# A change to a kernel

A Trainium2 kernel in Tile for eight cores. Each change is traced through the code before it is run; then its result is given, and at the end why.

## The inputs

From the reference program:

~~~python
kernel_name = 'mk_seq_postln_d1_jaxref_r8_c4c50a'
~~~

The reference program's inputs, by name, type and shape, before any split over the cores:

~~~text
L0_attn_x: bfloat16 [2, 1024, 256]
L0_attn_w_aq: bfloat16 [4, 4, 256, 128]
L0_attn_w_ak: bfloat16 [4, 256, 128]
L0_attn_w_av: bfloat16 [4, 256, 128]
L0_attn_w_ao: bfloat16 [4, 4, 128, 256]
L0_ffn_gate_w: bfloat16 [256, 64]
L0_ffn_bias: bfloat16 [64]
L0_ffn_w_gate: bfloat16 [64, 256, 96]
L0_ffn_w_up: bfloat16 [64, 256, 96]
L0_ffn_w_down: bfloat16 [64, 96, 256]
L0_ffn_ws_gate: bfloat16 [256, 96]
L0_ffn_ws_up: bfloat16 [256, 96]
L0_ffn_ws_down: bfloat16 [96, 256]
~~~

## The kernel

This version passes the check below.

~~~python
from contextlib import ExitStack
import numpy as np
import ml_dtypes
from concourse import mybir, bass
from concourse.kernels.custom_comms import mesh
F32 = mybir.dt.float32
F16 = mybir.dt.float16
BF = mybir.dt.bfloat16
A = mybir.AluOpType
AF = mybir.ActivationFunctionType
AX = mybir.AxisListType
G8 = [list(range(8))]
ET = mybir.EngineType
SCALE = float(128.0 ** -0.5)
def input_shard_spec():
    all3 = ("core_a", "core_b", "hbm")
    grp = ("core_b", "hbm")
    return {
        "L0_attn_x": ("core_a", None, None),
        "L0_attn_w_aq": (grp, None, None, None),
        "L0_attn_w_ak": (grp, None, None),
        "L0_attn_w_av": (grp, None, None),
        "L0_attn_w_ao": (grp, None, None, None),
        "L0_ffn_w_gate": (all3, None, None),
        "L0_ffn_w_up": (all3, None, None),
        "L0_ffn_w_down": (all3, None, None),
    }
def _bc(ap, d, n):
    shp = list(ap.shape)
    shp[d] = n
    return ap.broadcast_to(shp)
def _constants():
    bf = ml_dtypes.bfloat16
    pos = np.arange(1024, dtype=np.float32)[:, None]
    fr = np.power(np.float32(10000.0), -np.arange(64, dtype=np.float32) / np.float32(64))[None, :]
    ang = (pos * fr.astype(np.float32)).astype(np.float32)
    cos = np.cos(ang).astype(np.float32).T
    sin = np.sin(ang).astype(np.float32).T
    c = {}
    cs = np.stack([np.concatenate([cos, cos], 0), np.concatenate([-sin, sin], 0)], 1)
    c["cs0"] = np.ascontiguousarray(cs[:, :, 0:256]).reshape(128, 512)
    c["cs1"] = np.ascontiguousarray(cs[:, :, 256:512]).reshape(128, 512)
    c["cs2"] = np.ascontiguousarray(cs[:, :, 512:768]).reshape(128, 512)
    c["cs3"] = np.ascontiguousarray(cs[:, :, 768:1024]).reshape(128, 512)
    c["idf"] = np.eye(128, dtype=np.float32)
    c["idb"] = np.concatenate([np.eye(128), 0.25 * np.eye(128)], 1).astype(bf)
    k = np.arange(128)[:, None]
    m = np.arange(128)[None, :]
    c["tri"] = np.concatenate([k < m, k == m, np.ones((128, 128), bool)], 1).astype(np.float16)
    c["iota"] = np.tile(np.tile(np.arange(48) - 2047, 8)[None, :], (128, 1)).astype(np.float16)
    r = np.arange(8)
    p = np.arange(128)
    own = np.arange(2)[None, :, None] * 1024 + p[None, None, :] * 8 + r[:, None, None]
    c["own"] = np.tile(own.reshape(8, 1, 256), (1, 128, 1)).astype(np.float16)
    tid = np.arange(2)[None, None, :] * 1024 + p[:, None, None] * 8 + r[None, :, None]
    c["tid"] = tid.reshape(128, 16).astype(np.float16)
    sl = np.arange(3)[None, :] * 128 + p[:, None]
    c["sel8"] = (sl[:, :, None] // 48 == np.arange(8)).astype(np.float32).reshape(128, 24)
    return c
def _segments():
    out, j = [], 0
    for c in range(3):
        for e in range(8):
            a, b = max(e * 48, c * 128), min(e * 48 + 48, c * 128 + 128)
            if a < b:
                out.append((c, j, e, a - c * 128, b - a, a))
                j += 1
    return out
def _moe(tc, nc, sb, wk, outs, d):
    idh, hz = d["idh"], d["hz"]
    rr, gw, biasf, mhalf, idb, idf, tri, iota, tid, sel8, own = (d[k] for k in "rr gw biasf mhalf idb idf tri iota tid sel8 own".split())
    wsg, wsu, wsd, weg, weu, wed = (d[k] for k in "wsg wsu wsd weg weu wed".split())
    V, G, S, T = nc.vector, nc.gpsimd, nc.scalar, nc.tensor
    with tc.sbuf_pool(name="mo", bufs=1) as mo, tc.psum_pool(name="ps2", bufs=1) as ps, ExitStack() as es:
        es.enter_context(tc.manual_schedule(engines={ET.PE, ET.DVE, ET.Activation}))
        def psT(name, shape=(128, 512), dt=F32):
            return ps.tile(list(shape), dt, name=name, tag="T", bufs=2)
        def psG(name, shape=(128, 512), dt=F32):
            return ps.tile(list(shape), dt, name=name, tag="G", bufs=3)
        def psY(name, shape=(128, 512), dt=F32):
            return ps.tile(list(shape), dt, name=name, tag="Y", bufs=2)
        wps = ps.tile([128, 512], F32, name="wps")
        idr = idb
        def warm(n):
            for _ in range(n):
                T.matmul(wps[:], idr, wed_w, start=True, stop=True)
        wed_w = weg[:].rearrange("p e k f -> p (e k f)")[:, 0:512]
        z = sb.tile([128, 2, 256], F32, name="z")
        za = sb.tile([128, 2, 256], F32, name="za")
        zb = sb.tile([128, 256], F32, name="zb")
        V.tensor_tensor(out=za[:, 0, :], in0=rr[:, 0, :], in1=rr[:, 1, :], op=A.add)
        G.tensor_tensor(out=zb[:], in0=rr[:, 6, :], in1=rr[:, 7, :], op=A.add)
        V.tensor_tensor(out=za[:, 1, :], in0=rr[:, 4, :], in1=rr[:, 5, :], op=A.add)
        V.tensor_tensor(out=z[:, 0, :], in0=rr[:, 2, :], in1=rr[:, 3, :], op=A.add)
        V.tensor_tensor(out=z[:, 0, :], in0=z[:, 0, :], in1=za[:, 0, :], op=A.add)
        def stats(zt, b, tag):
            st = wk.tile([128, nc.vector.BN_STATS_DIM], F32, name="st")
            mv = sb.tile([128, nc.vector.BN_AGGR_DIM], F32, name="mv" + tag)
            ve = wk.tile([128, 1], F32, name="ve")
            rstd = sb.tile([128, 1], F32, name="rstd" + tag)
            V.bn_stats(out=st[:], in_=zt)
            V.bn_aggr(out=mv[:], in_=st[:])
            V.tensor_scalar(out=ve[:], in0=mv[:, 1:2], scalar1=1e-5, scalar2=None, op0=A.add)
            G.tensor_tensor(out=rstd[:], in0=ve[:], in1=mhalf[:, 0:1], op=A.pow)
            return mv, rstd
        zT = sb.tile([128, 2, 2, 128], F32, name="zT")
        mvs = [stats(z[:, 0, :], 0, "a0")]
        V.tensor_tensor(out=z[:, 1, :], in0=zb[:], in1=za[:, 1, :], op=A.add)
        mvs.append(stats(z[:, 1, :], 1, "a1"))
        for b in range(2):
            pt = psT("zt", (128, 256))
            for k in range(2):
                T.transpose(pt[:, k * 128:(k + 1) * 128], z[:, b, k * 128:(k + 1) * 128], idf[:])
            S.copy(out=zT[:, b, :, :].rearrange("p k t -> p (k t)"), in_=pt[:])
        lgs = []
        for b in range(2):
            lg = psY("lg")
            for k in range(2):
                T.matmul(lg[:, 0:64], zT[:, b, k, :], gw[:, k, :], start=(k == 0), stop=(k == 1))
            lgs.append(lg)
        warm(8)
        sc = sb.tile([128, 2, 64], F32, name="sc")
        for b in range(2):
            S.activation(out=sc[:, b, :], in_=lgs[b][:, 0:64], func=AF.Sigmoid, scale=mvs[b][1][:])
        sil = wk.tile([128, 1], F32, name="sil")
        S.activation(out=sil[:], in_=mhalf[:, 0:1], func=AF.Silu)
        x1h = sb.tile([128, 2, 256], F16, name="x1h")
        for b in range(2):
            V.tensor_scalar(out=x1h[:, b, :], in0=z[:, b, :], scalar1=mvs[b][0][:, 0:1], scalar2=mvs[b][1][:], op0=A.subtract, op1=A.mult)
        xaw = mo.tile([128, 8, 2, 265], F16, name="xaw")
        mesh.tile_mesh_allgather_device(tc, xaw[:, :, :, 0:256], x1h[:], "R p b m -> S p R b m", replica_groups=G8, stream="x")
        sbt = sb.tile([128, 2, 64], F32, name="sbt")
        V.tensor_tensor(out=sbt[:], in0=sc[:], in1=_bc(biasf[:].unsqueeze(1), 1, 2), op=A.add)
        g8 = sb.tile([128, 16, 8], F32, name="g8")
        sbg = sbt[:].rearrange("p b (g e) -> p (b g) e", g=8)
        for g in range(16):
            V.max(out=g8[:, g, :], in_=sbg[:, g, :])
        gs = sb.tile([128, 2, 8], F32, name="gs")
        V.tensor_tensor(out=gs[:].rearrange("p b g -> p (b g)").unsqueeze(2), in0=g8[:, :, 0:1], in1=g8[:, :, 1:2], op=A.add)
        gm = sb.tile([128, 2, 8], F32, name="gm")
        for b in range(2):
            V.max(out=gm[:, b, :], in_=gs[:, b, :])
        pen = sb.tile([128, 2, 8], F32, name="pen")
        V.tensor_tensor(out=pen[:], in0=gs[:], in1=_bc(gm[:, :, 3:4], 2, 8), op=A.is_lt)
        tmp = sb.tile([128, 2, 64], F32, name="tmp")
        V.scalar_tensor_tensor(out=tmp[:].rearrange("p b (g e) -> p (b g) e", g=8), in0=_bc(pen[:].rearrange("p b g -> p (b g)").unsqueeze(2), 2, 8), scalar=-1e30, in1=sbg, op0=A.mult, op1=A.add)
        tm = sb.tile([128, 2, 8], F32, name="tm")
        for b in range(2):
            V.max(out=tm[:, b, :], in_=tmp[:, b, :])
        sel = sb.tile([128, 8, 2, 8], F16, name="sel")
        V.tensor_tensor(out=sel[:].rearrange("p s b e -> p b s e"), in0=tmp[:].rearrange("p b (s e) -> p b s e", s=8), in1=_bc(_bc(tm[:, :, 5:6], 2, 8).unsqueeze(3), 3, 8), op=A.is_ge)
        sa = mo.tile([128, 8, 16], F16, name="sa")
        mesh.tile_mesh_alltoall_device(tc, sa[:], sel[:].rearrange("p s b e -> p s (b e)"), replica_groups=G8)
        wsl = sb.tile([128, 2, 64], F32, name="wsl")
        V.tensor_tensor(out=wsl[:].rearrange("p b (s e) -> p b s e", s=8), in0=sc[:].rearrange("p b (s e) -> p b s e", s=8), in1=sel[:].rearrange("p s b e -> p b s e"), op=A.mult)
        wsum = sb.tile([128, 2], F32, name="wsum")
        V.tensor_reduce(out=wsum[:].unsqueeze(2), in_=wsl[:], axis=AX.X, op=A.add)
        V.reciprocal(out=wsum[:], in_=wsum[:])
        wn = sb.tile([128, 8, 2, 8], F16, name="wn")
        for b in range(2):
            V.tensor_scalar(out=wn[:, :, b, :], in0=wsl[:, b, :].rearrange("p (s e) -> p s e", s=8), scalar1=wsum[:, b:b + 1], scalar2=2.5, op0=A.mult, op1=A.mult)
        wa = mo.tile([128, 8, 16], F16, name="wa")
        mesh.tile_mesh_alltoall_device(tc, wa[:], wn[:].rearrange("p s b e -> p s (b e)"), replica_groups=G8, stream="w")
        x1T = sb.tile([128, 2, 256], F16, name="x1T")
        pt = psG("x1t", (128, 2, 256), F16)
        for k in range(2):
            for b in range(2):
                T.transpose(pt[:, k, b * 128:(b + 1) * 128], x1h[:, b, k * 128:(k + 1) * 128], idh[:])
        S.copy(out=x1T[:], in_=pt[:])
        pg = psG("pg")
        pu = psG("pu")
        for k in range(2):
            T.matmul(pg[0:96, 0:256], wsg[:, k, :], x1T[:, k, :], start=(k == 0), stop=(k == 1))
        for k in range(2):
            T.matmul(pu[0:96, 0:256], wsu[:, k, :], x1T[:, k, :], start=(k == 0), stop=(k == 1))
        warm(8)
        gsh = sb.tile([96, 256], F32, name="gsh")
        hs = sb.tile([96, 256], BF, name="hs")
        S.activation(out=gsh[:], in_=pg[0:96, 0:256], func=AF.Silu)
        V.tensor_tensor(out=hs[:], in0=pu[0:96, 0:256], in1=gsh[:], op=A.mult)
        x1 = sb.tile([128, 2, 256], F32, name="x1")
        for b in range(2):
            V.tensor_scalar(out=x1[:, b, :], in0=z[:, b, :], scalar1=mvs[b][0][:, 0:1], scalar2=mvs[b][1][:], op0=A.subtract, op1=A.mult)
        L3, I1, ON = (tri[:, i * 128:(i + 1) * 128] for i in range(3))
        pp = psT("pp", (128, 8, 16))
        for k in range(8):
            T.matmul(pp[:, k:8, :], I1, sa[:, 0:8 - k, :], start=(k == 0), stop=False, skip_group_check=True)
        tot = sb.tile([128, 16], F16, name="tot")
        with nc.allow_low_precision("counts up to 8 are exact in fp16"):
            V.tensor_reduce(out=tot[:].unsqueeze(2), in_=sa[:].rearrange("p r f -> p f r"), axis=AX.X, op=A.add)
        T.matmul(pp[:], L3, _bc(tot[:].unsqueeze(1), 1, 8), start=False, stop=False, skip_group_check=True)
        T.matmul(pp[:, :, 8:16], ON, _bc(tot[:, 0:8].unsqueeze(1), 1, 8), start=False, stop=True, skip_group_check=True)
        posm = sb.tile([128, 128, 2], F16, name="posm")
        V.scalar_tensor_tensor(out=posm[:], in0=_bc(sa[:].rearrange("p r f -> p (r f)").unsqueeze(2), 2, 2), scalar=-2048.0, in1=_bc(pp[:].rearrange("p r f -> p (r f)").unsqueeze(2), 2, 2), op0=A.mult, op1=A.add)
        G.tensor_copy(out=xaw[:, :, :, 264:265].rearrange("p r b o -> p (r b) o"), in_=tid[:].unsqueeze(2))
        G.tensor_copy(out=xaw[:, :, :, 256:264], in_=wa[:].rearrange("p r (b e) -> p r b e", b=2))
        gp = [psG("gp%d" % c) for c in range(3)]
        iov = iota[:].rearrange("p (e s o) -> p e s o", e=8, o=2)
        for a in range(16):
            selm = mo.tile([128, 8, 24, 2], F16, name="selm", bufs=4)
            V.tensor_tensor(out=selm[:], in0=_bc(posm[:, a * 8:a * 8 + 8, :].unsqueeze(2), 2, 24), in1=iov, op=A.is_equal)
            sf = selm[:].rearrange("p e s o -> p (e s o)")
            for c in range(3):
                T.matmul(gp[c][:, 0:265], sf[:, c * 128:(c + 1) * 128], xaw[:, a // 2, a % 2, :], start=(a == 0), stop=(a == 15))
        xg = sb.tile([128, 3, 256], F16, name="xg")
        S.copy(out=xg[:, 0, :], in_=gp[0][:, 0:256])
        V.tensor_copy(xg[:, 1, :], gp[1][:, 0:256])
        S.copy(out=xg[:, 2, :], in_=gp[2][:, 0:256])
        tslot = sb.tile([128, 3], F16, name="tslot")
        wm = sb.tile([128, 3, 8], F32, name="wm")
        wslot = sb.tile([128, 3], F32, name="wslot")
        for c in range(3):
            V.tensor_copy(tslot[:, c:c + 1], gp[c][:, 264:265])
        ta = mo.tile([128, 8, 3], F16, name="ta")
        mesh.tile_mesh_allgather_device(tc, ta[:], tslot[:], "R p f -> S p R f", replica_groups=G8, stream="w")
        xgT = sb.tile([128, 2, 384], F16, name="xgT")
        for k in range(2):
            pt = psT("xgt", (128, 384), F16)
            for c in range(3):
                T.transpose(pt[:, c * 128:(c + 1) * 128], xg[:, c, k * 128:(k + 1) * 128], idh[:])
            if k == 0:
                V.tensor_copy(xgT[:, k, :], pt[:])
            else:
                S.copy(out=xgT[:, k, :], in_=pt[:])
        for c in range(3):
            V.tensor_tensor(out=wm[:, c, :], in0=gp[c][:, 256:264], in1=sel8[:, c * 8:c * 8 + 8], op=A.mult)
        V.tensor_reduce(out=wslot[:].unsqueeze(2), in_=wm[:], axis=AX.X, op=A.add)
        pg, pu = psY("peg"), psY("peu")
        for e in range(8):
            es_ = slice(e * 48, (e + 1) * 48)
            for w, p in ((weg, pg), (weu, pu)):
                for k in range(2):
                    T.matmul(p[0:96, es_], w[:, e, k, :], xgT[:, k, es_], start=(k == 0), stop=(k == 1))
        warm(3)
        ge = sb.tile([96, 384], F32, name="ge")
        S.activation(out=ge[:], in_=pg[0:96, 0:384], func=AF.Silu)
        for (c, j, e, col, w, s0) in _segments():
            V.tensor_tensor(out=hz[:, j, col:col + w], in0=pu[0:96, s0:s0 + w], in1=ge[:, s0:s0 + w], op=A.mult)
        do = sb.tile([128, 3, 256], BF, name="do")
        da = mo.tile([128, 3, 8, 256], BF, name="da")
        for c in range(3):
            pd = psG("pd")
            sg = [x for x in _segments() if x[0] == c]
            for i, (_, j, e, col, w, s0) in enumerate(sg):
                T.matmul(pd[:, 0:256], hz[:, j, :], wed[:, e, :], start=(i == 0), stop=(i == len(sg) - 1))
            S.activation(out=do[:, c, :], in_=pd[:, 0:256], func=AF.Copy, scale=wslot[:, c:c + 1])
            mesh.tile_mesh_allgather_device(tc, da[:, c], do[:, c, :], "R p f -> S p R f", replica_groups=G8, stream="d%d" % c)
        taf = sb.tile([128, 24], F32, name="taf")
        V.tensor_copy(taf[:], ta[:].rearrange("p r c -> p (r c)"))
        ct = mo.tile([128, 3, 8, 256], BF, name="ct")
        for c in range(3):
            for r in range(8):
                V.tensor_scalar(out=ct[:, c, r, :], in0=own[:], scalar1=taf[:, r * 3 + c:r * 3 + c + 1], scalar2=None, op0=A.is_equal)
        warm(6)
        yp = [psY("y0"), psY("y1")]
        for b in range(2):
            T.matmul(yp[b][:, 0:256], hs[:, b * 128:(b + 1) * 128], wsd[:], start=True, stop=False)
        z3 = sb.tile([128, 2, 256], F32, name="z3")
        fin = sb.tile([128, 2, 256], BF, name="fin")
        fa = mo.tile([128, 2, 8, 256], BF, name="fa")
        ov = outs[0].rearrange("b (p r) m -> b p (r m)", r=8)
        for c in range(3):
            for b in range(2):
                for r in range(8):
                    T.matmul(yp[b][:, 0:256], ct[:, c, r, b * 128:(b + 1) * 128], da[:, c, r, :], start=False, stop=(c == 2 and r == 7))
        for b in range(2):
            V.tensor_tensor(out=z3[:, b, :], in0=yp[b][:, 0:256], in1=x1[:, b, :], op=A.add)
            mv, rstd = stats(z3[:, b, :], b, "b%d" % b)
            V.tensor_scalar(out=fin[:, b, :], in0=z3[:, b, :], scalar1=mv[:, 0:1], scalar2=rstd[:], op0=A.subtract, op1=A.mult)
            mesh.tile_mesh_allgather_device(tc, fa[:, b], fin[:, b, :], "R p f -> S p R f", replica_groups=G8, stream="d%d" % b)
            fv = fa[:, b].rearrange("p r m -> p (r m)")
            nc.sync.dma_start(out=ov[b, 0:64], in_=fv[0:64])
            nc.scalar.dma_start(out=ov[b, 64:128], in_=fv[64:128])
def kernel(tc, ins, outs):
    nc = tc.nc
    cd = {k: nc.inline_tensor(v, name="kc_" + k) for k, v in _constants().items()}
    x_in = ins["L0_attn_x"]
    wq_in, wk_in, wv_in, wo_in = (ins["L0_attn_w_" + s] for s in ("aq", "ak", "av", "ao"))
    with tc.sbuf_pool(name="sb", bufs=1) as sb, tc.sbuf_pool(name="wk", bufs=2) as wk, ExitStack() as att:
        at = att.enter_context(tc.sbuf_pool(name="at", bufs=1))
        ps = att.enter_context(tc.psum_pool(name="ps", bufs=1))
        def const(name, dt, eng, pool=None):
            tl = (pool or sb).tile([128, cd[name].shape[1]], dt, name="c_" + name)
            eng.dma_start(out=tl[:], in_=cd[name][:, :])
            return tl
        xn = at.tile([128, 8, 256], BF, name="xn")
        xv = x_in.rearrange("b (t p) m -> p (b t) m", p=128)
        wk_s = at.tile([128, 2, 128], BF, name="wk_s")
        wkr_s = at.tile([128, 2, 128], BF, name="wkr_s")
        wv_s = at.tile([128, 2, 128], BF, name="wv_s")
        wq_s = at.tile([128, 4, 2, 128], BF, name="wq_s")
        wqr_s = at.tile([128, 4, 2, 128], BF, name="wqr_s")
        nc.sync.dma_start(out=xn[:, 0:4, :], in_=xv[:, 0:4, :])
        idb2 = const("idb", BF, nc.scalar)
        idb, idq = idb2[:, 0:128], idb2[:, 128:256]
        nc.scalar.dma_start(out=wq_s[:], in_=wq_in.rearrange("g h (k p) d -> p (g h) k d", p=128))
        nc.sync.dma_start(out=wk_s[:], in_=wk_in.rearrange("g (k p) d -> p (g k) d", p=128))
        cs = [const("cs0", F32, nc.sync, at)]
        nc.sync.dma_start(out=wv_s[:], in_=wv_in.rearrange("g (k p) d -> p (g k) d", p=128))
        cs.append(const("cs1", F32, nc.sync, at))
        nc.sync.dma_start(out=xn[:, 4:8, :], in_=xv[:, 4:8, :])
        cs.append(const("cs2", F32, nc.sync, at))
        cs.append(const("cs3", F32, nc.sync, at))
        idf = const("idf", F32, nc.sync)
        wo_s = at.tile([128, 4, 256], BF, name="wo_s")
        nc.sync.dma_start(out=wo_s[:], in_=wo_in.rearrange("g h d m -> d (g h) m"))
        gw_b = sb.tile([128, 2, 64], BF, name="gw_b")
        nc.sync.dma_start(out=gw_b[:], in_=ins["L0_ffn_gate_w"].rearrange("(k p) e -> p k e", p=128))
        bias_b = sb.tile([128, 64], BF, name="bias_b")
        nc.sync.dma_start(out=bias_b[:], in_=_bc(ins["L0_ffn_bias"][:].unsqueeze(0), 0, 128))
        tri = const("tri", F16, nc.sync)
        iota = const("iota", F16, nc.sync)
        tid = const("tid", F16, nc.sync)
        sel8 = const("sel8", F32, nc.sync)
        pid = nc.sync.partition_id()
        own = sb.tile([128, 256], F16, name="own")
        nc.sync.dma_start(out=own[:], in_=cd["own"][bass.ds(pid, 1), :, :].rearrange("r p f -> (r p) f"))
        wsg = sb.tile([128, 2, 96], BF, name="wsg")
        wsu = sb.tile([128, 2, 96], BF, name="wsu")
        wsd = sb.tile([96, 256], BF, name="wsd")
        nc.sync.dma_start(out=wsg[:], in_=ins["L0_ffn_ws_gate"].rearrange("(k p) f -> p k f", p=128))
        nc.sync.dma_start(out=wsu[:], in_=ins["L0_ffn_ws_up"].rearrange("(k p) f -> p k f", p=128))
        nc.sync.dma_start(out=wsd[:], in_=ins["L0_ffn_ws_down"][:, :])
        weg = sb.tile([128, 8, 2, 96], BF, name="weg")
        weu = sb.tile([128, 8, 2, 96], BF, name="weu")
        wed = sb.tile([96, 8, 256], BF, name="wed")
        nc.sync.dma_start(out=weg[:], in_=ins["L0_ffn_w_gate"].rearrange("e (k p) f -> p e k f", p=128))
        nc.sync.dma_start(out=weu[:], in_=ins["L0_ffn_w_up"].rearrange("e (k p) f -> p e k f", p=128))
        nc.sync.dma_start(out=wed[:], in_=ins["L0_ffn_w_down"].rearrange("e f m -> f e m"))
        gw = sb.tile([128, 2, 64], F32, name="gw")
        biasf = sb.tile([128, 64], F32, name="biasf")
        onem = sb.tile([128, 128], F32, name="onem")
        mhalf = sb.tile([128, 2], F32, name="mhalf")
        idh = sb.tile([128, 128], F16, name="idh")
        hz = sb.tile([96, 10, 128], BF, name="hz")
        rcs = sb.tile([128, 8, 4], F32, name="rcs")
        rs = sb.tile([128, 8, 256], F32, name="rs")
        rr = sb.tile([128, 8, 256], F32, name="rr")
        def psS(name, shape=(128, 512), dt=F32):
            return ps.tile(list(shape), dt, name=name, tag="S", bufs=4)
        def psT(name, shape=(128, 512), dt=F32):
            return ps.tile(list(shape), dt, name=name, tag="T", bufs=2)
        xT = at.tile([128, 2, 1024], BF, name="xT")
        xTp = at.tile([128, 2, 1024], BF, name="xTp")
        kh = at.tile([128, 8, 128], F16, name="kh")
        kl = at.tile([128, 8, 128], F16, name="kl")
        qh = at.tile([128, 8, 4, 128], F16, name="qh")
        ql = at.tile([128, 8, 4, 128], F16, name="ql")
        vv = at.tile([128, 8, 257], F16, name="vv")
        def u_const():
            nc.vector.memset(vv[:, :, 128:129], 1.0)
            nc.gpsimd.tensor_copy(out=wkr_s[:, :, 0:64], in_=wk_s[:, :, 64:128])
            nc.gpsimd.tensor_copy(out=wkr_s[:, :, 64:128], in_=wk_s[:, :, 0:64])
            for a, b in ((0, 64), (64, 0)):
                nc.gpsimd.tensor_copy(out=wqr_s[:, :, :, a:a + 64], in_=wq_s[:, :, :, b:b + 64])
        def u_xT(qt):
            pt = psS("xt", (128, 2, 256), BF)
            for k in range(2):
                for j in range(2):
                    nc.tensor.transpose(pt[:, k, j * 128:(j + 1) * 128], xn[:, qt * 2 + j, k * 128:(k + 1) * 128], idb)
            nc.vector.tensor_copy(xT[:, :, qt * 256:qt * 256 + 256], pt[:])
        def u_xTp(qt):
            sl = slice(qt * 256, qt * 256 + 256)
            for k in range(2):
                nc.gpsimd.tensor_copy(out=xTp[:, k, sl].rearrange("p (t r i) -> p t r i", r=8, i=16), in_=xT[:, k, sl].rearrange("p (t i r) -> p t r i", r=8, i=16))
        def rope(ws, wrs, qt, oh, ol, perm, shift):
            n = len(ws)
            sl = slice(qt * 256, qt * 256 + 256)
            cq = cs[qt][:].rearrange("p (a f) -> p a f", a=2)
            pa = psS("pa", (128, n, 256))
            for h in range(n):
                for k in range(2):
                    nc.tensor.matmul(pa[:, h, :], ws[h][:, k, :], xT[:, k, sl], start=(k == 0), stop=(k == 1))
            t1 = at.tile([128, n, 256], F32, name="t1", bufs=2)
            t2 = at.tile([128, n, 256], F32, name="t2", bufs=2)
            t3 = at.tile([128, n, 2, 128], F32, name="t3", bufs=2)
            def tab(a, p0=0, p1=128):
                t = _bc(cq[p0:p1, a:a + 1, :], 1, n) if n > 1 else cq[p0:p1, a:a + 1, :]
                return t if not perm else t.rearrange("p h (t i r) -> p h t i r", t=2, i=16)
            def src(ap):
                return ap if not perm else ap.rearrange("p h (t i r) -> p h t i r", t=2, i=16)
            def dst(ap):
                return ap if not perm else ap.rearrange("p h (t r i) -> p h t i r", t=2, i=16)
            if shift:
                nc.vector.tensor_tensor(out=dst(t1[:]), in0=src(pa[:]), in1=tab(0), op=A.mult)
                nc.vector.tensor_tensor(out=dst(t2[0:64]), in0=src(pa[64:128]), in1=tab(1, 0, 64), op=A.mult)
                nc.vector.tensor_tensor(out=dst(t2[64:128]), in0=src(pa[0:64]), in1=tab(1, 64, 128), op=A.mult)
            else:
                pb = psS("pb", (128, n, 256))
                for h in range(n):
                    for k in range(2):
                        nc.tensor.matmul(pb[:, h, :], wrs[h][:, k, :], xT[:, k, sl], start=(k == 0), stop=(k == 1))
                nc.vector.tensor_tensor(out=dst(t1[:]), in0=src(pa[:]), in1=tab(0), op=A.mult)
                nc.vector.tensor_tensor(out=dst(t2[:]), in0=src(pb[:]), in1=tab(1), op=A.mult)
            nc.gpsimd.tensor_tensor(out=t3[:].rearrange("p h t f -> p h (t f)"), in0=t1[:], in1=t2[:], op=A.add)
            t3v = t3[:].rearrange("p h t f -> p t h f")
            nc.scalar.copy(out=oh, in_=t3v)
            nc.vector.tensor_tensor(out=ol, in0=t3v, in1=oh, op=A.subtract)
        def u_k(qt, shift):
            ts = slice(qt * 2, qt * 2 + 2)
            rope([wk_s], [wkr_s], qt, kh[:, ts, :].unsqueeze(2), kl[:, ts, :].unsqueeze(2), False, shift)
        def u_q(qt, hp, shift):
            ts = slice(qt * 2, qt * 2 + 2)
            hs = slice(hp * 2, hp * 2 + 2)
            rope([wq_s[:, hp * 2 + i] for i in range(2)], [wqr_s[:, hp * 2 + i] for i in range(2)], qt, qh[:, ts, hs, :], ql[:, ts, hs, :], True, shift)
        def u_v(qt):
            pv = psS("pv", (128, 2, 128))
            for j in range(2):
                for k in range(2):
                    nc.tensor.matmul(pv[:, j, :], xT[:, k, (qt * 2 + j) * 128:(qt * 2 + j + 1) * 128], wv_s[:, k, :], start=(k == 0), stop=(k == 1))
            ts = slice(qt * 2, qt * 2 + 2)
            nc.scalar.copy(out=vv[:, ts, 0:128], in_=pv[:])
            nc.vector.tensor_tensor(out=vv[:, ts, 129:257], in0=pv[:], in1=vv[:, ts, 0:128], op=A.subtract)
        def quarter(qt, shift):
            return [lambda: u_xT(qt), lambda: u_k(qt, shift), lambda: u_q(qt, 0, shift), lambda: u_q(qt, 1, shift), lambda: u_v(qt), lambda: u_xTp(qt)]
        P = {}
        def u_S(t, kb):
            s = psS("s")
            qhf = qh[:, t, :, :].rearrange("p h q -> p (h q)")
            qlf = ql[:, t, :, :].rearrange("p h q -> p (h q)")
            nc.tensor.matmul(s[:], kh[:, kb, :], qhf, start=True, stop=False)
            nc.tensor.matmul(s[:], kh[:, kb, :], qlf, start=False, stop=False)
            nc.tensor.matmul(s[:], kl[:, kb, :], qhf, start=False, stop=True)
            p32 = at.tile([128, 512], F32, name="p32", bufs=3)
            phi = at.tile([128, 512], BF, name="phi", bufs=18)
            plo = at.tile([128, 512], BF, name="plo", bufs=18)
            nc.scalar.activation(out=phi[:], in_=s[:], func=AF.Exp, scale=SCALE)
            nc.scalar.activation(out=p32[:], in_=s[:], func=AF.Exp, scale=SCALE)
            if kb == t:
                for z in (phi, p32):
                    nc.gpsimd.affine_select(out=z[:], in_=z[:], compare_op=A.is_ge, fill=0.0, base=0, pattern=[[0, 4], [1, 8], [8, 16]], channel_multiplier=-1)
            nc.vector.tensor_tensor(out=plo[:], in0=p32[:], in1=phi[:], op=A.subtract)
            P[t, kb] = (phi, plo)
        O = {}
        def u_PV(t, h):
            hp, hh = h // 2, h % 2
            if hh == 0:
                O[t, hp] = ps.tile([128, 2, 256], F32, name="o", tag="O", bufs=2)
                O[t, hp, "n"] = wk.tile([128, 2, 128], F32, name="on")
            o, on = O[t, hp], O[t, hp, "n"]
            hsl = slice(h * 128, h * 128 + 128)
            for kb in range(t + 1):
                phi, plo = P[t, kb]
                nc.tensor.matmul(o[:, hh, 0:129], phi[:, hsl], vv[:, kb, 0:129], start=(kb == 0), stop=False)
                nc.tensor.matmul(o[:, hh, 0:128], phi[:, hsl], vv[:, kb, 129:257], start=False, stop=False, skip_group_check=True)
                nc.tensor.matmul(o[:, hh, 0:129], plo[:, hsl], vv[:, kb, 0:129], start=False, stop=(kb == t))
            if hh == 1:
                rc = rcs[:, t, hp * 2:hp * 2 + 2].unsqueeze(2)
                nc.vector.reciprocal(out=rc, in_=o[:, :, 128:129])
                nc.vector.tensor_tensor(out=on[:], in0=o[:, :, 0:128], in1=_bc(rc, 2, 128), op=A.mult)
        def u_oT(t, hp):
            ot = psT("ot", (128, 256))
            for h in range(2):
                nc.tensor.transpose(ot[:, h * 128:h * 128 + 128], O[t, hp, "n"][:, h, :], idf[:])
            oh = wk.tile([128, 256], F16, name="oh")
            ol = wk.tile([128, 256], F16, name="ol")
            nc.scalar.copy(out=oh[:], in_=ot[:])
            nc.vector.tensor_tensor(out=ol[:], in0=ot[:], in1=oh[:], op=A.subtract)
            O[t, hp, "T"] = (oh, ol)
        def u_proj(t, hp):
            oh, ol = O[t, hp, "T"]
            if hp == 0:
                O[t, "r"] = psT("rp", (128, 256))
            rp = O[t, "r"]
            for h in range(2):
                nc.tensor.matmul(rp[:], oh[:, h * 128:h * 128 + 128], wo_s[:, hp * 2 + h, :], start=(hp == 0 and h == 0), stop=False, skip_group_check=True)
            if hp == 0:
                for k in range(2):
                    nc.tensor.matmul(rp[:, k * 128:k * 128 + 128], xTp[:, k, t * 128:t * 128 + 128], idq, start=False, stop=False, skip_group_check=True)
            for h in range(2):
                nc.tensor.matmul(rp[:], ol[:, h * 128:h * 128 + 128], wo_s[:, hp * 2 + h, :], start=False, stop=(hp == 1 and h == 1), skip_group_check=True)
            if hp == 1:
                nc.scalar.copy(out=rs[:, t, :], in_=rp[:])
                mesh.tile_mesh_alltoall_device(tc, rr[t * 16:(t + 1) * 16, :, :], rs[:, t, :], "R (S a) c -> S a R c", replica_groups=G8)
        def u_gate():
            nc.gpsimd.memset(onem[:], 1.0 / 256.0)
            nc.gpsimd.memset(mhalf[:], -0.5)
            nc.gpsimd.tensor_scalar(out=hz[:], in0=wed[:, 0:5, :].rearrange("p e m -> p (e m)").rearrange("p (j c) -> p j c", j=10), scalar1=0.0, scalar2=None, op0=A.mult)
            nc.gpsimd.tensor_copy(out=idh[:], in_=idb)
            nc.gpsimd.tensor_copy(out=gw[:], in_=gw_b[:])
            nc.gpsimd.tensor_copy(out=biasf[:], in_=bias_b[:])
            gm = psT("gmean")
            for k in range(2):
                nc.tensor.matmul(gm[:, 0:64], onem[:], gw[:, k, :], start=(k == 0), stop=(k == 1))
            nc.vector.tensor_tensor(out=gw[:], in0=gw[:], in1=_bc(gm[:, 0:64].unsqueeze(1), 1, 2), op=A.subtract)
        def S_units(t):
            return [(lambda kb=kb: u_S(t, kb)) for kb in [t] + list(range(t))]
        def merge(*lists):
            items = [((i + 0.5) / len(a), n, f) for n, a in enumerate(lists) if a for i, f in enumerate(a)]
            return [f for _, _, f in sorted(items, key=lambda z: z[:2])]
        with tc.manual_schedule(engines={ET.PE}):
            u_const()
            q0, q1, q2, q3 = (quarter(i, i >= 2) for i in range(4))
            for u in q0 + merge(S_units(0) + S_units(1), q1):
                u()
            extra = {0: q2[0:2], 1: q2[2:4], 2: q2[4:], 3: q3[0:3], 4: q3[3:] + [u_gate]}
            pend = []
            for t in range(8):
                a = merge(S_units(t + 1) if 0 < t < 7 else [], extra.get(t, []))
                if t == 1:
                    a = a
                b = [(lambda h=h: u_PV(t, h)) for h in range(4)]
                seq = merge(b, a) if t else b + a
                nb = 0
                for f in seq:
                    f()
                    if f in b:
                        nb += 1
                        if nb == 1 and pend:
                            pend.pop(0)()
                        elif nb == 2 and pend:
                            pend.pop(0)()
                        elif nb == 3:
                            u_oT(t, 0)
                        elif nb == 4:
                            u_proj(t, 0)
                pend = [lambda t=t: u_oT(t, 1), lambda t=t: u_proj(t, 1)]
                if t == 7:
                    for f in pend:
                        f()
            sg = wk.tile([128, 1], F32, name="sg")
            nc.scalar.activation(out=sg[:], in_=mhalf[:, 0:1], func=AF.Sigmoid)
        att.close()
        _moe(tc, nc, sb, wk, outs, dict(rr=rr, idh=idh, hz=hz, rcs=rcs, gw=gw, biasf=biasf, mhalf=mhalf, idb=idb, idf=idf, tri=tri, iota=iota, tid=tid, sel8=sel8, own=own, wsg=wsg, wsu=wsu, wsd=wsd, weg=weg, weu=weu, wed=wed))
~~~

## The check

Each version is built for the chip and then run in the instruction-level simulator with its race detector on. The run must end, and the outputs must be finite and agree with the reference within bounds. A version can fail by a data race, a semaphore race, a deadlock, NaN or inf, wrong values, a read of memory that it has not written, or a refusal by the build. The simulator fills memory that was never written with NaN and refuses most reads of bytes that still belong to an earlier tile. Tile gives a tile its slot at its first write; tiles of one tag take their slots in the order in which the code first writes them, while other ready work may be reordered; a deadlock over slots is found when the kernel is built. The race detector takes semaphore waits and drains, with what follows from them, as order. Queue order serves between TensorE's matmuls and transposes, except in the row-tile case below; on another engine it does not order a compute instruction's write after an earlier compute instruction's read, whatever the distance. It also counts as data races, when nothing orders them, two engines on one PSUM bank and 32-partition quadrant, reads included; two matmuls from different row tiles of one tiling mode into one bank and quadrant; and two Pool instructions in which different Q7 cores both read or both write the same 16 partitions, the cores being counted from each operand's start partition. A wait on an engine's compute instruction covers its earlier compute instructions. Most reads of SBUF or PSUM bytes last written under another tensor's name are refused, padding included.

## Change 1, to the kernel above

~~~diff
--- before.py
+++ after.py
@@ -290,13 +290,15 @@
         wv_s = at.tile([128, 2, 128], BF, name="wv_s")
         wq_s = at.tile([128, 4, 2, 128], BF, name="wq_s")
         wqr_s = at.tile([128, 4, 2, 128], BF, name="wqr_s")
-        nc.sync.dma_start(out=xn[:, 0:4, :], in_=xv[:, 0:4, :])
+        pre = sb.tile([128, 1], F32, name="pre")
+        nc.sync.dma_start(out=xn[:, 0:2, :], in_=xv[:, 0:2, :])
         idb2 = const("idb", BF, nc.scalar)
         idb, idq = idb2[:, 0:128], idb2[:, 128:256]
-        nc.scalar.dma_start(out=wq_s[:], in_=wq_in.rearrange("g h (k p) d -> p (g h) k d", p=128))
-        nc.sync.dma_start(out=wk_s[:], in_=wk_in.rearrange("g (k p) d -> p (g k) d", p=128))
-        cs = [const("cs0", F32, nc.sync, at)]
-        nc.sync.dma_start(out=wv_s[:], in_=wv_in.rearrange("g (k p) d -> p (g k) d", p=128))
+        nc.sync.dma_start(out=wk_s[:], in_=wk_in.rearrange("g (p k) d -> p (g k) d", k=2))
+        cs = [const("cs0", F32, nc.scalar, at)]
+        nc.sync.dma_start(out=wq_s[:], in_=wq_in.rearrange("g h (p k) d -> p (g h) k d", k=2))
+        nc.sync.dma_start(out=wv_s[:], in_=wv_in.rearrange("g (p k) d -> p (g k) d", k=2))
+        nc.sync.dma_start(out=xn[:, 2:4, :], in_=xv[:, 2:4, :])
         cs.append(const("cs1", F32, nc.sync, at))
         nc.sync.dma_start(out=xn[:, 4:8, :], in_=xv[:, 4:8, :])
         cs.append(const("cs2", F32, nc.sync, at))
@@ -347,8 +349,17 @@
         qh = at.tile([128, 8, 4, 128], F16, name="qh")
         ql = at.tile([128, 8, 4, 128], F16, name="ql")
         vv = at.tile([128, 8, 257], F16, name="vv")
+        later = []
+        ROPE_LAG = [1]
+        def defer(n, f):
+            later.append([n, f])
         def u_const():
             nc.vector.memset(vv[:, :, 128:129], 1.0)
+            nc.vector.memset(pre[:], 0.0)
+            nc.scalar.activation(out=pre[:], in_=pre[:], func=AF.Exp)
+            for j in range(10):
+                nc.gpsimd.memset(hz[:, j, :], 0.0)
+            nc.gpsimd.memset(mhalf[:], -0.5)
             nc.gpsimd.tensor_copy(out=wkr_s[:, :, 0:64], in_=wk_s[:, :, 64:128])
             nc.gpsimd.tensor_copy(out=wkr_s[:, :, 64:128], in_=wk_s[:, :, 0:64])
             for a, b in ((0, 64), (64, 0)):
@@ -357,7 +368,7 @@
             pt = psS("xt", (128, 2, 256), BF)
             for k in range(2):
                 for j in range(2):
-                    nc.tensor.transpose(pt[:, k, j * 128:(j + 1) * 128], xn[:, qt * 2 + j, k * 128:(k + 1) * 128], idb)
+                    nc.tensor.transpose(pt[:, k, j * 128:(j + 1) * 128], xn[:, qt * 2 + j, :].rearrange("p (m k) -> p k m", k=2)[:, k, :], idb)
             nc.vector.tensor_copy(xT[:, :, qt * 256:qt * 256 + 256], pt[:])
         def u_xTp(qt):
             sl = slice(qt * 256, qt * 256 + 256)
@@ -394,8 +405,10 @@
                 nc.vector.tensor_tensor(out=dst(t2[:]), in0=src(pb[:]), in1=tab(1), op=A.mult)
             nc.gpsimd.tensor_tensor(out=t3[:].rearrange("p h t f -> p h (t f)"), in0=t1[:], in1=t2[:], op=A.add)
             t3v = t3[:].rearrange("p h t f -> p t h f")
-            nc.scalar.copy(out=oh, in_=t3v)
-            nc.vector.tensor_tensor(out=ol, in0=t3v, in1=oh, op=A.subtract)
+            def back():
+                nc.scalar.copy(out=oh, in_=t3v)
+                defer(1, lambda: nc.vector.tensor_tensor(out=ol, in0=t3v, in1=oh, op=A.subtract))
+            defer(ROPE_LAG[0], back)
         def u_k(qt, shift):
             ts = slice(qt * 2, qt * 2 + 2)
             rope([wk_s], [wkr_s], qt, kh[:, ts, :].unsqueeze(2), kl[:, ts, :].unsqueeze(2), False, shift)
@@ -410,7 +423,7 @@
                     nc.tensor.matmul(pv[:, j, :], xT[:, k, (qt * 2 + j) * 128:(qt * 2 + j + 1) * 128], wv_s[:, k, :], start=(k == 0), stop=(k == 1))
             ts = slice(qt * 2, qt * 2 + 2)
             nc.scalar.copy(out=vv[:, ts, 0:128], in_=pv[:])
-            nc.vector.tensor_tensor(out=vv[:, ts, 129:257], in0=pv[:], in1=vv[:, ts, 0:128], op=A.subtract)
+            defer(1, lambda: nc.vector.tensor_tensor(out=vv[:, ts, 129:257], in0=pv[:], in1=vv[:, ts, 0:128], op=A.subtract))
         def quarter(qt, shift):
             return [lambda: u_xT(qt), lambda: u_k(qt, shift), lambda: u_q(qt, 0, shift), lambda: u_q(qt, 1, shift), lambda: u_v(qt), lambda: u_xTp(qt)]
         P = {}
@@ -429,7 +442,7 @@
             if kb == t:
                 for z in (phi, p32):
                     nc.gpsimd.affine_select(out=z[:], in_=z[:], compare_op=A.is_ge, fill=0.0, base=0, pattern=[[0, 4], [1, 8], [8, 16]], channel_multiplier=-1)
-            nc.vector.tensor_tensor(out=plo[:], in0=p32[:], in1=phi[:], op=A.subtract)
+            defer(2 if kb == t else 1, lambda: nc.vector.tensor_tensor(out=plo[:], in0=p32[:], in1=phi[:], op=A.subtract))
             P[t, kb] = (phi, plo)
         O = {}
         def u_PV(t, h):
@@ -466,7 +479,7 @@
                 nc.tensor.matmul(rp[:], oh[:, h * 128:h * 128 + 128], wo_s[:, hp * 2 + h, :], start=(hp == 0 and h == 0), stop=False, skip_group_check=True)
             if hp == 0:
                 for k in range(2):
-                    nc.tensor.matmul(rp[:, k * 128:k * 128 + 128], xTp[:, k, t * 128:t * 128 + 128], idq, start=False, stop=False, skip_group_check=True)
+                    nc.tensor.matmul(rp[:].rearrange("p (m k) -> p k m", k=2)[:, k, :], xTp[:, k, t * 128:t * 128 + 128], idq, start=False, stop=False, skip_group_check=True)
             for h in range(2):
                 nc.tensor.matmul(rp[:], ol[:, h * 128:h * 128 + 128], wo_s[:, hp * 2 + h, :], start=False, stop=(hp == 1 and h == 1), skip_group_check=True)
             if hp == 1:
@@ -474,8 +487,6 @@
                 mesh.tile_mesh_alltoall_device(tc, rr[t * 16:(t + 1) * 16, :, :], rs[:, t, :], "R (S a) c -> S a R c", replica_groups=G8)
         def u_gate():
             nc.gpsimd.memset(onem[:], 1.0 / 256.0)
-            nc.gpsimd.memset(mhalf[:], -0.5)
-            nc.gpsimd.tensor_scalar(out=hz[:], in0=wed[:, 0:5, :].rearrange("p e m -> p (e m)").rearrange("p (j c) -> p j c", j=10), scalar1=0.0, scalar2=None, op0=A.mult)
             nc.gpsimd.tensor_copy(out=idh[:], in_=idb)
             nc.gpsimd.tensor_copy(out=gw[:], in_=gw_b[:])
             nc.gpsimd.tensor_copy(out=biasf[:], in_=bias_b[:])
@@ -488,22 +499,40 @@
         def merge(*lists):
             items = [((i + 0.5) / len(a), n, f) for n, a in enumerate(lists) if a for i, f in enumerate(a)]
             return [f for _, _, f in sorted(items, key=lambda z: z[:2])]
-        with tc.manual_schedule(engines={ET.PE}):
+        with tc.manual_schedule(engines={ET.PE, ET.DVE, ET.Activation}):
             u_const()
             q0, q1, q2, q3 = (quarter(i, i >= 2) for i in range(4))
-            for u in q0 + merge(S_units(0) + S_units(1), q1):
-                u()
+            def flush():
+                while later:
+                    later.pop(0)[1]()
+            def emit(f):
+                if f is flush:
+                    return f()
+                old = later[:]
+                del later[:]
+                f()
+                new = later[:]
+                del later[:]
+                for d in old:
+                    d[0] -= 1
+                    if d[0] <= 0:
+                        d[1]()
+                    else:
+                        later.append(d)
+                later.extend(new)
+            for u in q0 + [flush] + merge(S_units(0) + S_units(1), q1) + [flush]:
+                emit(u)
+            ROPE_LAG[0] = 2
             extra = {0: q2[0:2], 1: q2[2:4], 2: q2[4:], 3: q3[0:3], 4: q3[3:] + [u_gate]}
             pend = []
             for t in range(8):
                 a = merge(S_units(t + 1) if 0 < t < 7 else [], extra.get(t, []))
-                if t == 1:
-                    a = a
+                flush()
                 b = [(lambda h=h: u_PV(t, h)) for h in range(4)]
                 seq = merge(b, a) if t else b + a
                 nb = 0
                 for f in seq:
-                    f()
+                    emit(f)
                     if f in b:
                         nb += 1
                         if nb == 1 and pend:
@@ -516,9 +545,10 @@
                             u_proj(t, 0)
                 pend = [lambda t=t: u_oT(t, 1), lambda t=t: u_proj(t, 1)]
                 if t == 7:
+                    sg = wk.tile([128, 1], F32, name="sg")
+                    nc.scalar.activation(out=sg[:], in_=mhalf[:, 0:1], func=AF.Sigmoid)
                     for f in pend:
                         f()
-            sg = wk.tile([128, 1], F32, name="sg")
-            nc.scalar.activation(out=sg[:], in_=mhalf[:, 0:1], func=AF.Sigmoid)
+            assert not later
         att.close()
         _moe(tc, nc, sb, wk, outs, dict(rr=rr, idh=idh, hz=hz, rcs=rcs, gw=gw, biasf=biasf, mhalf=mhalf, idb=idb, idf=idf, tri=tri, iota=iota, tid=tid, sel8=sel8, own=own, wsg=wsg, wsu=wsu, wsd=wsd, weg=weg, weu=weu, wed=wed))
~~~

### Trace

1. Hunks, in order.
- Loads: new `pre` [128,1]; `xn` split 0:2, 2:4, 4:8; `wk_s`, `wq_s`, `wv_s` switch from `(k p)` to `(p k)`; `cs0` moves to the scalar queue, `wq_s` to sync.
- `u_const`: a memset and an Exp on `pre`; ten memsets of `hz`; a memset of `mhalf`. New `later`, `defer`, `ROPE_LAG`.
- `u_xT`: transposes columns at step 2.
- `rope`, `u_v`, `u_S`: the low-part subtractions (and rope's copy) are deferred. Pools touched: `t3` (2 slots), PSUM tag S (4), `p32` (3), `plo` (18).
- `u_proj`: residual matmul writes `rp` at step 2.
- `u_gate`: loses the `mhalf` and `hz` writes.
- Driver: DVE and Activation join the manual schedule; `emit`, `flush`; `sg` moves before the last `pend`.

2. Layout. Does every consumer of the contraction see the same order? The weights put row 2p+k at partition p, slice k. `xn[:, qt*2+j, :].rearrange("p (m k) -> p k m", k=2)[:, k, :]` puts column 2m+k at partition m, slice k of `xT`. K, Q and V all contract `xT[:, k, sl]` with `[:, k, :]` of those weights, so the pairs match. `wkr_s` and `wqr_s` swap halves of d only. `wo_s`, `gw_b` and the shared weights keep their layouts, and their partners (`oh`/`ol`, `zT`, `x1T`) come from natural column order. Consistent.

3. Residual. `xTp[:, k]` holds column 2m+k at partition m; times `idq` it gives 0.25·x for 128 columns m. The output `rp[:].rearrange("p (m k) -> p k m", k=2)[:, k, :]` places them at 2m+k. For k=0 and k=1 together this covers all 256 columns once. The bits: the first `rp[:]` matmul has `start=True` over all 256 columns, so the strided matmuls with `start=False` add. The Trainium skill's PSUM page says a strided output sets bits only on the columns it addresses, and that a non-contiguous AP slows matmuls. The output is fp32 in one bank, 128 columns. Legal.

4. The strided transpose input is bf16 from SBUF, step 2, with partitions from dim 0; its PSUM output is unit step as before. The even-run rule for narrow transposes concerns the output, which has runs of 128. Closed.

5. Loads. `xn` tiles 0:2, 2:4 and 4:8 cover all 8; `u_xT(0)` needs 0:2. The list `cs` still receives 0, 1, 2, 3 in order. `idb`, `cs0` go out on scalar, which Tile may wait on like any DMA. No size changes beyond 4 bytes for `pre`.

6. Early constants. `pre` is memset by DVE before the in-place Exp. `hz` is [96,10,128]: j = 0..9 covers all, and later only segment columns are overwritten in `_moe`, so the zeros survive. `mhalf` [128,2] is written before `sg`. The removed `hz` write also read `wed`; no other use depended on that. Closed.

7. `emit` by hand. It takes `old`, empties `later`, runs `f`, saves `new`, then decrements `old`. A `back` that runs calls `defer`, which appends the subtraction to `later`, and `new` follows. Nothing is lost. Closures bind names local to each `rope`, `u_v` or `u_S` call, so no late binding of a loop variable occurs.

8. Is a low part read before it is traced? First phase: `q0`, then `flush`, which loops until `later` is empty, including subtractions appended by `back`. Next comes the merge: xT(1), S(0,0), k(1), q(1,0), S(1,1), q(1,1), v(1), S(1,0), xTp(1). S(0) and S(1) need tiles 0 and 1, both in quarter 0, already flushed. The second `flush` finishes quarter 1, `vv` and the `plo` tiles of t = 0, 1.

9. Main loop. Each t begins with `flush()`. t=0: PV(0), then xT(2), k(2). t=1: S(2), quarter 1, with q(2,0), q(2,1). t=2: S(3), with v(2), xTp(2). t=3: S(4) reads quarter 2; its last rope units were in t=1, flushed at t=2, and `vv` at t=3. t=4: S(5), with q(3,1), v, xTp, gate. t=5: S(6), quarter 3 flushed. PV(t) reads `plo` for S(t), emitted in t-1 and flushed. At t=7 `a` is empty and PV defers nothing, so `assert not later` holds.

10. Can the deferred readers deadlock `t3` with two slots? In quarter 0 with lag 1: k writes `t3`#0; q(0,0) writes #1, then copy#0; q(0,1) traces its add into #2 before sub#0 has been traced. The add is on Pool, which is not manual, and must wait for #0. On DVE the order is t1#2, t2#2, sub#0. For its slot t1#2 waits only for add#0; sub#0 waits for copy#0, which waits for add#0. Nothing ahead of sub#0 needs add#2, so sub#0 runs, the slot frees, and add#2 follows. #3 needs sub#1, which likewise depends only on earlier ropes.

11. Lag 2: copy follows unit e+2 and sub follows e+3. The closest case would have ropes at e, e+1, e+2. The copy of the third is traced after e+4, past sub of the first at e+3, so neither ACT nor DVE queues behind something that needs the third add. t=1 and t=3 have at most two ropes, separated by PV or S units. A flush emits pending items in order. No cycle.

12. `p32` with three slots: a diagonal S at e subtracts after e+2; even consecutive S units give #3 at e+3, later than sub#0. `plo`/`phi`: at t=6, 7 + 8 = 15 tiles, under 18. `pv` holds one of four S slots for one further unit, which takes at most two (`pa`, `pb`). None wraps.

13. In-order DVE and ACT with the T and O tags. `rp` of t lives from the fourth PV to the second PV of t+1; only `ot` of (t,1) comes between. `gm` falls in t=4 after the third PV's `ot`, when `rp`(3) is gone; `rp`(4) comes after. `on` and O tiles alternate, with each reader traced before the second following write. `oh`/`ol` are read by `u_proj` before reuse. No wrap against trace order.

14. Races: the deferred operations are still traced after their producers, and before their consumers, so Tile derives the semaphores. `pv` is read by ACT then DVE in one bank; the subtraction also needs the ACT copy's result, so it waits on it. `affine_select` precedes the deferred subtraction in the trace. `sg` touches only `mhalf` and its own tile. Closed.

15. Weighing. No wrong layout, missing writer or unordered access is found. The riskiest new access is the third `t3` add, whose slot depends on a subtraction traced later; it closes because `defer(1, lambda: nc.vector.tensor_tensor(out=ol, ...))` runs on DVE without needing that add. What remains is the builder's handling of that order. The forecast is a pass.

Verdict before the run: it passes the check (chance of passing: 80 in 100).

### Result

The version passed the check.

## Why change 1 passed

A near version read memory that it had not written, or went out of bounds:

~~~text
concourse.bass_interp.WorkerFailure: Worker process crashed during simulation: 1 (exit code 1), 2 (exit code 1), 3 (exit code 1), 4 (exit code 1), 5 (exit code 1), 6 (exit code 1), 8 (exit code 1)
Worker 1 raised RuntimeError: Attempt to read data for sbuf tensor plo_1416 (id: 232) accessed memory that's potentially conflicting with
- plo_947 (line 439, id: 166)
(The other workers' errors are in this exception's `raised`, and on stderr.)
~~~

From that version to this one:

~~~diff
--- before.py
+++ after.py
@@ -503,6 +503,10 @@
             u_const()
             q0, q1, q2, q3 = (quarter(i, i >= 2) for i in range(4))
+            def flush():
+                while later:
+                    later.pop(0)[1]()
             def emit(f):
-                n = len(later)
+                if f is flush:
+                    return f()
                 old = later[:]
                 del later[:]
@@ -517,5 +521,5 @@
                         later.append(d)
                 later.extend(new)
-            for u in q0 + merge(S_units(0) + S_units(1), q1):
+            for u in q0 + [flush] + merge(S_units(0) + S_units(1), q1) + [flush]:
                 emit(u)
             ROPE_LAG[0] = 2
@@ -524,4 +528,5 @@
             for t in range(8):
                 a = merge(S_units(t + 1) if 0 < t < 7 else [], extra.get(t, []))
+                flush()
                 b = [(lambda h=h: u_PV(t, h)) for h in range(4)]
                 seq = merge(b, a) if t else b + a
~~~

The weakest point is a `plo` subtraction that `defer` moves past its own unit. `emit` runs `f()` before the older deferred entries, so a unit that needs an entry still pending reads too early.

At t=6 `a` holds the eight units of `S_units(7)`, the last at 7.5/8 = 0.9375. The last PV stands at 3.5/4 = 0.875, so S(7,6) ends the sequence with its subtraction pending. At t=7 `a` is empty and PV(7,0) comes first, reading every `plo` of t=7. At t=2 to 6 the first item of `a` precedes the first PV (0.125), so its `emit` traces the pending entry in time.

The line that keeps this right is `flush()` at the head of each t, built on `while later: later.pop(0)[1]()`. Without it, the near version's run refused a read of `plo_1416` in memory that `plo_947` still held. The message does not name the unit, but in the near version's order P[7,6], the 36th of 36, is the only `plo` tile read before its write is traced. With 18 slots it takes one that an earlier tile, here `plo_947`, had held.

The rule comes from the check: a tile gets its slot at its first write, and most reads of bytes that belong to an earlier tile are refused. With the flush, the subtraction is traced before PV(7,0), and Tile orders the two.

The trace in hindsight. Step 9 decided it: "PV(t) reads `plo` for S(t), emitted in t-1 and flushed". It did not single out t=7, where `a` is empty and only the flush saves S(7,6).

Step 12 ends "None wraps", which is false if it is read as no reuse: `u_S` creates 1+2+...+8 = 36 `plo` tiles for 18 slots, so slots are reused, as the near version's message shows. Its live count of 7 + 8 = 15 is right, under the 18 slots.

The pass settles step 15's doubt about the builder: the third `t3` add, traced before the first subtraction, made no deadlock. It settles nothing about the chip.

To carry over. When a change defers the write of a tile by a count of units, find each place where the reader is emitted within that count of units, especially where the filler list is empty, and check that the queue is flushed before it.
